# Return stage of the second layer's permuted expert FFN: row loads, bias and scatter-back matmuls

A Trainium2 kernel in raw Bass, reviewed for correctness before it was run.

## The reference

~~~python
import numpy as np
import jax
import jax.numpy as jnp
def _softmax(x, axis=-1):
    return jax.nn.softmax(x, axis=axis)
def _gelu(x):
    return jax.nn.gelu(x, approximate=True)
def _silu(x):
    return jax.nn.silu(x)
def _sigmoid(x):
    return jax.nn.sigmoid(x)
def _layernorm(x, axis=-1, eps=1e-05):
    m = jnp.mean(x, axis=axis, keepdims=True)
    v = jnp.var(x, axis=axis, keepdims=True)
    return (x - m) / jnp.sqrt(v + eps)
def _scatter_add(tgt, idx, src, axis=0):
    return tgt.at[idx].add(src)
def _segment_sum(src, seg, n):
    return jax.ops.segment_sum(src, seg, n)
kernel_name = 'mk_xattn_ffn_d2_seqx_r4_760c85'
def setup_inputs(seed: int=0):
    np.random.seed(seed)
    _w = jnp.asarray
    def _rec_inputs():
        import jax
        import jax.numpy as jnp
        _rk = jax.random.key(seed)
        x = 7.22e-05 + 1 * jax.random.normal(jax.random.fold_in(_rk, 1), (16, 256, 256), jnp.float32)
        _lenS = 256 - jax.random.randint(jax.random.fold_in(_rk, 7), (16,), 0, max(1, 256 // 4) + 1, jnp.int32)
        _lenS2 = 256 - jax.random.randint(jax.random.fold_in(_rk, 8), (16,), 0, max(1, 256 // 4) + 1, jnp.int32)
        _ctx_1024P = jax.random.normal(jax.random.fold_in(_rk, 11), (16, 16, 256), jnp.float32)
        _ctx_1024c = jax.random.dirichlet(jax.random.fold_in(_rk, 511), 0.3 * jnp.ones((16,), jnp.float32), (16, 256))
        _ctx_1024t = jnp.einsum('bsk,bkd->bsd', _ctx_1024c, _ctx_1024P)
        _ctx_1024t = _ctx_1024t * jax.lax.rsqrt(jnp.mean(jnp.square(_ctx_1024t)) + 1e-12) * 0.953939
        ctx_1024 = 4.13588e-05 + 0.999923 * (_ctx_1024t + 0.3 * jax.random.normal(jax.random.fold_in(_rk, 611), (16, 256, 256), jnp.float32))
        return (x, ctx_1024)
    x, ctx_1024 = _rec_inputs()
    def _L0_xattn_setup():
        import jax, jax.numpy as jnp
        import numpy as np
        N_HEAD = 16
        key = jax.random.key(seed)
        ks = jax.random.split(key, 5)
        b, l, d = (4, 512, 256)
        dh = d // N_HEAD
        return {'q': jax.random.normal(ks[0], (b, l, d), dtype=jnp.float32), 'kv': jax.random.normal(ks[1], (b, l, d), dtype=jnp.float32), 'Wq': jax.random.normal(ks[2], (d, d), dtype=jnp.float32) * 0.02, 'Wkv': jax.random.normal(ks[3], (2 * dh, d), dtype=jnp.float32) * 0.02, 'Wc': jax.random.normal(ks[4], (d, d), dtype=jnp.float32) * 0.02}
    _L0_xattn_all = _L0_xattn_setup()
    _L0_xattn_in = {k: v for k, v in _L0_xattn_all.items() if k in ('Wq', 'Wkv', 'Wc')}
    del _L0_xattn_all
    def _L0_ffn_setup():
        import jax, jax.numpy as jnp
        import numpy as np
        E, D, MULT, K = (8, 256, 4, 2)
        B, S = (4, 512)
        H = MULT * D
        key = jax.random.key(seed)
        k0, k1, k2, k3 = jax.random.split(key, 4)
        x = jax.random.normal(k0, (B, S, D), dtype=jnp.float32)
        Wr = jax.random.normal(k1, (E, D), dtype=jnp.float32) * D ** (-0.5)
        W1 = jax.random.normal(k2, (E, D, H), dtype=jnp.float32) * D ** (-0.5)
        b1 = jnp.zeros((E, H), dtype=jnp.float32)
        W2 = jax.random.normal(k3, (E, H, D), dtype=jnp.float32) * H ** (-0.5)
        b2 = jnp.zeros((E, D), dtype=jnp.float32)
        return {'x': x, 'Wr': Wr, 'W1': W1, 'b1': b1, 'W2': W2, 'b2': b2}
    _L0_ffn_all = _L0_ffn_setup()
    _L0_ffn_in = {k: v for k, v in _L0_ffn_all.items() if k in ('Wr', 'W1', 'b1', 'W2', 'b2')}
    del _L0_ffn_all
    def _L1_xattn_setup():
        import jax, jax.numpy as jnp
        import numpy as np
        DIM = 256
        NUM_HEADS = 16
        DIM_HEAD = 64
        INNER = NUM_HEADS * DIM_HEAD
        SCALE = DIM_HEAD ** (-0.5)
        def _layernorm(x, gamma, beta, eps=1e-05):
            mu = jnp.mean(x, axis=-1, keepdims=True)
            var = jnp.mean(jnp.square(x - mu), axis=-1, keepdims=True)
            return (x - mu) * jax.lax.rsqrt(var + eps) * gamma + beta
        key = jax.random.key(seed)
        ks = jax.random.split(key, 8)
        B, SQ, SK = (2, 512, 1024)
        x = jax.random.normal(ks[0], (B, SQ, DIM), dtype=jnp.float32)
        context = jax.random.normal(ks[1], (B, SK, DIM), dtype=jnp.float32)
        ln_gamma = jnp.ones((DIM,), jnp.float32)
        ln_beta = jnp.zeros((DIM,), jnp.float32)
        w_q = jax.random.normal(ks[2], (DIM, INNER), dtype=jnp.float32) / np.sqrt(DIM)
        w_kv = jax.random.normal(ks[3], (DIM, 2 * INNER), dtype=jnp.float32) / np.sqrt(DIM)
        w_out = jax.random.normal(ks[4], (INNER, DIM), dtype=jnp.float32) / np.sqrt(INNER)
        b_out = jnp.zeros((DIM,), jnp.float32)
        gate = jnp.array([0.5], jnp.float32)
        return {'x': x, 'context': context, 'ln_gamma': ln_gamma, 'ln_beta': ln_beta, 'w_q': w_q, 'w_kv': w_kv, 'w_out': w_out, 'b_out': b_out, 'gate': gate}
    _L1_xattn_all = _L1_xattn_setup()
    _L1_xattn_in = {k: v for k, v in _L1_xattn_all.items() if k in ('ln_gamma', 'ln_beta', 'w_q', 'w_kv', 'w_out', 'b_out', 'gate')}
    del _L1_xattn_all
    def _L1_ffn_setup():
        import jax, jax.numpy as jnp
        import numpy as np
        DM, NEXPERTS, SETS, ESIZE = (256, 32, 4, 32)
        B, S = (2, 2048)
        key = jax.random.key(seed)
        ks = jax.random.split(key, 7)
        sc = 0.02
        return {'x': jax.random.normal(ks[0], (B, S, DM), jnp.float32), 'Wc': jax.random.normal(ks[1], (DM, NEXPERTS, SETS), jnp.float32) * sc, 'bc': jax.random.normal(ks[2], (NEXPERTS, SETS), jnp.float32) * sc, 'W1': jax.random.normal(ks[3], (NEXPERTS, SETS, DM, ESIZE), jnp.float32) * sc, 'b1': jax.random.normal(ks[4], (NEXPERTS, SETS, ESIZE), jnp.float32) * sc, 'W2': jax.random.normal(ks[5], (NEXPERTS, SETS, DM, ESIZE), jnp.float32) * sc, 'b2': jax.random.normal(ks[6], (NEXPERTS, SETS, DM), jnp.float32) * sc}
    _L1_ffn_all = _L1_ffn_setup()
    _L1_ffn_in = {k: v for k, v in _L1_ffn_all.items() if k in ('Wc', 'bc', 'W1', 'b1', 'W2', 'b2')}
    del _L1_ffn_all
    return {'x': x, 'ctx_1024': ctx_1024, 'L0_xattn_Wq': _L0_xattn_in['Wq'], 'L0_xattn_Wkv': _L0_xattn_in['Wkv'], 'L0_xattn_Wc': _L0_xattn_in['Wc'], 'L0_ffn_Wr': _L0_ffn_in['Wr'], 'L0_ffn_W1': _L0_ffn_in['W1'], 'L0_ffn_b1': _L0_ffn_in['b1'], 'L0_ffn_W2': _L0_ffn_in['W2'], 'L0_ffn_b2': _L0_ffn_in['b2'], 'L1_xattn_ln_gamma': _L1_xattn_in['ln_gamma'], 'L1_xattn_ln_beta': _L1_xattn_in['ln_beta'], 'L1_xattn_w_q': _L1_xattn_in['w_q'], 'L1_xattn_w_kv': _L1_xattn_in['w_kv'], 'L1_xattn_w_out': _L1_xattn_in['w_out'], 'L1_xattn_b_out': _L1_xattn_in['b_out'], 'L1_xattn_gate': _L1_xattn_in['gate'], 'L1_ffn_Wc': _L1_ffn_in['Wc'], 'L1_ffn_bc': _L1_ffn_in['bc'], 'L1_ffn_W1': _L1_ffn_in['W1'], 'L1_ffn_b1': _L1_ffn_in['b1'], 'L1_ffn_W2': _L1_ffn_in['W2'], 'L1_ffn_b2': _L1_ffn_in['b2']}
def reference(x, ctx_1024, L0_xattn_Wq, L0_xattn_Wkv, L0_xattn_Wc, L0_ffn_Wr, L0_ffn_W1, L0_ffn_b1, L0_ffn_W2, L0_ffn_b2, L1_xattn_ln_gamma, L1_xattn_ln_beta, L1_xattn_w_q, L1_xattn_w_kv, L1_xattn_w_out, L1_xattn_b_out, L1_xattn_gate, L1_ffn_Wc, L1_ffn_bc, L1_ffn_W1, L1_ffn_b1, L1_ffn_W2, L1_ffn_b2):
    import jax
    import jax.numpy as jnp
    def _L0_xattn_ref(q, kv, Wq, Wkv, Wc):
        import jax, jax.numpy as jnp
        import numpy as np
        N_HEAD = 16
        b, l, d = q.shape
        h = N_HEAD
        dh = d // h
        qp = jnp.einsum('bld,ed->ble', q, Wq)
        scores = jnp.einsum('bld,bmd->blm', qp, kv)
        idx = jnp.argmax(scores, axis=-1)
        mem = jnp.take_along_axis(kv, idx[..., None], axis=1)
        mkv = jnp.einsum('bld,ed->ble', mem, Wkv)
        mk, mv = jnp.split(mkv, 2, axis=-1)
        qh = qp.reshape(b, l, h, dh).transpose(0, 2, 1, 3)
        scale = 1.0 / np.sqrt(dh).astype(np.float32)
        logits = jnp.einsum('bhld,bmd->bhlm', qh, mk) * scale
        attn = jax.nn.softmax(logits, axis=-1)
        out = jnp.einsum('bhlm,bmd->bhld', attn, mv)
        out = out.transpose(0, 2, 1, 3).reshape(b, l, d)
        return jnp.einsum('bld,ed->ble', out, Wc)
    def _L0_ffn_ref(x, Wr, W1, b1, W2, b2):
        import jax, jax.numpy as jnp
        import numpy as np
        E, D, MULT, K = (8, 256, 4, 2)
        B, S = (4, 512)
        H = MULT * D
        probs = jax.nn.softmax(jnp.einsum('bsd,ed->bse', x, Wr), axis=-1)
        topv, topi = jax.lax.top_k(probs, K)
        combine = jnp.sum(topv[..., None] * jax.nn.one_hot(topi, E, dtype=x.dtype), axis=2)
        def body(acc, params):
            w1, bb1, w2, bb2, ce = params
            h = jax.nn.gelu(jnp.einsum('bsd,dh->bsh', x, w1) + bb1, approximate=False)
            y = jnp.einsum('bsh,hd->bsd', h, w2) + bb2
            return (acc + ce[..., None] * y, None)
        cE = jnp.moveaxis(combine, -1, 0)
        out, _ = jax.lax.scan(body, jnp.zeros_like(x), (W1, b1, W2, b2, cE))
        return out
    def _L1_xattn_ref(x, context, ln_gamma, ln_beta, w_q, w_kv, w_out, b_out, gate):
        import jax, jax.numpy as jnp
        import numpy as np
        DIM = 256
        NUM_HEADS = 16
        DIM_HEAD = 64
        INNER = NUM_HEADS * DIM_HEAD
        SCALE = DIM_HEAD ** (-0.5)
        def _layernorm(x, gamma, beta, eps=1e-05):
            mu = jnp.mean(x, axis=-1, keepdims=True)
            var = jnp.mean(jnp.square(x - mu), axis=-1, keepdims=True)
            return (x - mu) * jax.lax.rsqrt(var + eps) * gamma + beta
        B, SQ, _ = x.shape
        SK = context.shape[1]
        xn = _layernorm(x, ln_gamma, ln_beta)
        q = (xn @ w_q).reshape(B, SQ, NUM_HEADS, DIM_HEAD)
        kv = context @ w_kv
        k, v = jnp.split(kv, 2, axis=-1)
        k = k.reshape(B, SK, NUM_HEADS, DIM_HEAD)
        v = v.reshape(B, SK, NUM_HEADS, DIM_HEAD)
        scores = jnp.einsum('bqhd,bkhd->bhqk', q * SCALE, k)
        attn = jax.nn.softmax(scores, axis=-1)
        out = jnp.einsum('bhqk,bkhd->bqhd', attn, v).reshape(B, SQ, INNER)
        out = out @ w_out + b_out
        return out * jnp.tanh(gate[0])
    def _L1_ffn_ref(x, Wc, bc, W1, b1, W2, b2):
        import jax, jax.numpy as jnp
        import numpy as np
        DM, NEXPERTS, SETS, ESIZE = (256, 32, 4, 32)
        B, S = (2, 2048)
        b, s, d = x.shape
        g = Wc.shape[1]
        grouped = x.reshape(b, s // g, g, d)
        logits = jnp.einsum('bntd,des->bntes', grouped, Wc) + bc
        tie = jnp.linspace(0.0, 1e-06, g, dtype=x.dtype).reshape(-1, 1, 1)
        logits = logits + tie
        perm = (logits == jnp.max(logits, axis=-3, keepdims=True)).astype(x.dtype)
        permuted = jnp.einsum('bntd,bntes->bnesd', grouped, perm)
        inner = jax.nn.relu(jnp.einsum('bnesd,esdf->bnesf', permuted, W1) + b1)
        result_permuted = jnp.einsum('bnesf,esdf->bnesd', inner, W2) + b2
        result = jnp.einsum('bnesd,bntes->bntd', result_permuted, perm)
        return result.reshape(b, s, d)
    x = x + _L0_xattn_ref(_layernorm(x, axis=-1), ctx_1024, L0_xattn_Wq, L0_xattn_Wkv, L0_xattn_Wc)
    x = x + _L0_ffn_ref(_layernorm(x, axis=-1), L0_ffn_Wr, L0_ffn_W1, L0_ffn_b1, L0_ffn_W2, L0_ffn_b2)
    x = x + _L1_xattn_ref(_layernorm(x, axis=-1), ctx_1024, L1_xattn_ln_gamma, L1_xattn_ln_beta, L1_xattn_w_q, L1_xattn_w_kv, L1_xattn_w_out, L1_xattn_b_out, L1_xattn_gate)
    x = x + _L1_ffn_ref(_layernorm(x, axis=-1), L1_ffn_Wc, L1_ffn_bc, L1_ffn_W1, L1_ffn_b1, L1_ffn_W2, L1_ffn_b2)
    return x
_drawn_inputs = setup_inputs
def setup_inputs(seed=0):
    import zlib
    import numpy as np
    out = dict(_drawn_inputs(seed))
    spreads = {'L0_ffn_b1': (0.0, 0.1),
     'L0_ffn_b2': (0.0, 0.1),
     'L1_xattn_ln_gamma': (1.0, 0.6),
     'L1_xattn_ln_beta': (0.0, 0.666),
     'L1_xattn_b_out': (0.0, 0.1)}
    factors = {'L0_xattn_Wq': 3.024, 'L1_ffn_b1': 8.0}
    for name, (base, spread) in spreads.items():
        noise = np.random.default_rng([zlib.crc32(name.encode()), seed]).standard_normal(out[name].shape)
        drawn = base * np.exp(spread * noise) if base else spread * noise
        out[name] = jnp.asarray(drawn.astype(out[name].dtype))
    for name, factor in factors.items():
        out[name] = (out[name] * factor).astype(out[name].dtype)
    return out
~~~

## The kernel before

This version failed with a semaphore race:

~~~text
SemaphoreRace: PE (I-16528) waits for semaphore $224 d_r20 >= 16, which can be met by Activation (I-28051) (incremented it to 16) and also by Activation (I-28054) (incremented it to 64): on hardware the wait may pass after either.
~~~

Parts that the change does not touch are left out, as marked.

~~~python
from collections import deque
import numpy as np
import concourse.bass as bass
from concourse import mybir
NCONST = 976
TF = 256
NTF = 39
FFN_AT = 60 * 1024
KV_AT = 95 * 1024
WKV_AT = 123 * 1024
W2ROW = 2048 + 256 + 8
U = 128
EPS = 1e-5
class Waits:
    def __init__(self, e):
        self.e, self.passed = e, {}
    def wait_ge(self, sem, n):
        if n > self.passed.get(id(sem), 0):
            self.passed[id(sem)] = n
            self.e.wait_ge(sem, n)
class Chain:
    def __init__(self, sem, w):
# ... lines 23 to 67 left out
def build(nc, A, OUT):
# ... lines 69 to 72 left out
    ALU = mybir.AluOpType
    ACT = mybir.ActivationFunctionType
    AX = mybir.AxisListType
    def sem(name):
        return nc.alloc_semaphore(name)
    base = nc.sbuf_base if isinstance(nc.sbuf_base, int) else nc.sbuf_base()
    keep = Arena(nc, (base + 31) // 32 * 32)
    PS = [nc.alloc_psum_tensor(f"ps{i}", [128, 512], fp32) for i in range(8)]
    xs = nc.dram_tensor("xs_scratch", (NTF * TF, 256), fp32).ap()
    ys = nc.dram_tensor("ys_scratch", (NTF * TF, 256), fp32).ap()
    qd = [nc.dram_tensor(f"q_scratch{i}", (2, 256, 256), fp32).ap() for i in range(2)]
    ctd = nc.dram_tensor("ctx_scratch", (16, 2, 128, 512), fp32).ap()
    kd = nc.dram_tensor("k_scratch", (16, 128, 2048), fp32).ap()
    vd = nc.dram_tensor("v_scratch", (16, 128, 2048), fp32).ap()
    rpd = nc.dram_tensor("rp_scratch", (64, 4, 32, 256), fp32).ap()
    X = keep("X", [128, 32, 256], fp32)
    CST = keep("CST", [128, NCONST], fp32)
# ... lines 90 to 93 left out
    ST = keep("ST", [128, 32, 6], fp32)
    MV = keep("MV", [128, 32, 2], fp32)
    MV2 = keep("MV2", [128, 32, 2], fp32)
    RSTD = keep("RSTD", [128, 32], fp32)
    RSTD2 = keep("RSTD2", [128, 32], fp32)
    LTMP = keep("LTMP", [128, 4, 32], fp32)
    W12 = keep("W12", [128, 2, 32], fp32)
    SLI = keep("SLI", [128, 2, 32], i32)
    WIX = keep("WIX", [128, NTF + 1], i32)
# ... lines 103 to 105 left out
    PAIRS = ((0, 0), (0, 1), (1, 0))
    SB, TB, OB = (0, 1, 2), (3, 4), 5
# ... lines 108 to 148 left out
    class Attn:
        def __init__(self, layer, mem, heads_last):
            L = layer
# ... lines 152 to 204 left out
    WQ = mem("WQ", [128, 2, 256], fp32)
    WKV = mem("WKV", [128, 2, 144], fp32)
    WC = mem("WC", [128, 4, 256], fp32)
    CT = [mem(f"CT{i}", [128, 2, 256], fp32) for i in range(2)]
    XN = mem("XNa", [128, 2, 256], fp32)
    XNT = mem("XNTa", [128, 2, 256], fp32)
    QT = mem("QT", [128, 2, 256], fp32)
    QH = mem("QH", [128, 2, 256], f32r)
    QL = mem("QL", [128, 2, 256], f32r)
    QS = [mem(f"QS{i}", [128, 8, 256], f32r) for i in range(2)]
    CKV = mem("CKV", [128, 2, 144], fp32)
    MX = mem("MX", [128, 2, 8], fp32)
    MI = mem("MI", [128, 2, 8], u32)
    MIF = mem("MIF", [128, 2], fp32)
    OH = mem("OH", [128, 2, 256], fp32)
    OHT = mem("OHT", [128, 2, 256], fp32)
    MKB = [mem(f"MKB{i}", [128, 2, 256], f32r) for i in range(2)]
    MVV = [mem(f"MVV{i}", [128, 2, 32], fp32) for i in range(2)]
    OT = [mem(f"OT{i}", [128, 4, 256], fp32) for i in range(2)]
    ZERO = mem("ZERO", [128, 256], fp32)
    CHL = [[mem(f"CHL{i}{j}", [128, 512], f32r) for j in range(2)] for i in range(2)]
# ... lines 226 to 228 left out
    WS = mem_w("WS", [128, 2, 2048], fp32)
# ... lines 230 to 254 left out
    NSPLIT = nsplit
# ... lines 256 to 508 left out
    XNF = mem("XNF", [128, 32, 256], fp32)
    WR = mem("WR", [128, 2, 8], fp32)
    XT2 = [mem(f"XT2{i}", [128, 2, 256], fp32) for i in range(2)]
    R = {n: mem("R" + n, [128, 32, 8], fp32) for n in ("L", "E", "P", "EQ", "O1", "O2", "C", "T", "I", "J", "SL")}
    r32 = {n: mem("r" + n, [128, 32], fp32) for n in ("mx", "s", "i", "a")}
    CMP = mem("CMP", [128, 8, 16], fp32)
    TL = mem("TL", [128, 8], fp32)
    TI = mem("TI", [128, 8], fp32)
    TJ = mem("TJ", [128, 8], fp32)
    TC = mem("TC", [128, NTF, 8], fp32)
    TE = mem("TE", [128, NTF], fp32)
# ... lines 520 to 527 left out
    CHR = [mem_k(f"CHR{i}", [128, 2, 512], f32r) for i in range(3)]
    KVS = [mem_k(f"KVS{i}", [128, 512], fp32) for i in range(8)]
# ... lines 530 to 538 left out
    KVB = (2, 3, 4, 5, 7)
# ... lines 540 to 545 left out
    def kv_pe(e, w, b):
        w.wait_ge(d_kc[b % 3], 16 * (b // 3 + 1))
        c = [CHR[b % 3][:, j, :].rearrange("p (a b) -> p a b", a=2) for j in range(2)]
        for n in range(8):
            t = 8 * b + n
            M = PS[KVB[t % 5]]
# ... lines 552 to 725 left out
    XR = [mem(f"XR{i}", [128, 2, 256], fp32) for i in range(3)]
    XRP = [[mem(f"XRP{i}{j}", [128, 512], f32r) for j in range(2)] for i in range(2)]
    HF = [mem(f"HF{i}", [128, 512], fp32) for i in range(2)]
    HP = [[mem(f"HP{i}{j}", [128, 8, 256], f32r) for j in range(2)] for i in range(2)]
    YS = [mem(f"YS{i}", [128, 2, 256], fp32) for i in range(2)]
    BB = [mem(f"BB{i}", [128, 256], fp32) for i in range(2)]
# ... lines 732 to 877 left out
    GY = [mem(f"GY{i}", [128, 256], fp32) for i in range(4)]
# ... lines 879 to 881 left out
    GB = mem("GB", [128, 2, 2], fp32)
    BO = mem("BO", [128, 256], fp32)
    TG = mem("TG", [128, 2], fp32)
    KS = mem("KS", [128, 2048], fp32)
    XNP = [mem(f"XNP{i}", [128, 2, 256], f32r) for i in range(2)]
# ... lines 887 to 889 left out
    WT = [mem(f"WT{i}", [128, 2048], fp32) for i in range(2)]
# ... lines 891 to 1060 left out
    def act_l1(e, w):
# ... lines 1062 to 1066 left out
        w.wait_ge(d_w0_w1, 96)
        e.activation(TG[:, 1:2], TG[:, 0:1], ACT.Tanh).then_inc(s_tanh, 1)
        for s in seq1:
            step, n = s[0], s[1]
            if step == "e":
                a1.exp_act(e, w, n)
            elif step == "t":
                a1.turn_act(e, w, n, n - 3)
            elif step == "q":
                M, _, _ = m1(s)
                w.wait_ge(s_qm1, 4 * n + s[2] + 1)
                w.wait_ge(a1.s_sc, keys_read(n, s[2]))
                e.activation(flat(Q1[0][:, 2 * s[2]:2 * s[2] + 2, :]), M[:, :], ACT.Copy).then_inc(s_qh, 1)
            elif step == "kk":
                w.wait_ge(d_kl, 16 * (n + 1))
                w.wait_ge(a1.s_sc, keys_read(n, s[2]))
                e.activation(flat(K1[0][:, 2 * s[2]:2 * s[2] + 2, :]), KS[:, 512 * s[2]:512 * s[2] + 512], ACT.Copy).then_inc(s_kh, 1)
    def pool_l1(e, w):
        def c_gather(b):
            w.wait_ge(s_ca, 4 * b)
            for n in range(4):
                e.indirect_dma_start(
                    out=GY[n][:, :], out_offset=None, in_=ys[:, :],
                    in_offset=bass.IndirectOffsetOnAxis(ap=SLI[:, n % 2, 2 * b + n // 2:2 * b + n // 2 + 1], axis=0)).then_inc(d_gy[n], 16)
        c_gather(0)
        newton_pool(e, w, stat1["a", 0], 0, 2, RSTD)
        c_gather(1)
        newton_pool(e, w, stat1["m", 0], 0, 2, RSTD2)
        for s in seq1:
            step, n = s[0], s[1]
            if step == "g":
                a1.norm_pool(e, w, n)
            elif step == "ca":
                newton_pool(e, w, stat1["a", n], 2 * n, 2, RSTD)
            elif step == "cm":
                newton_pool(e, w, stat1["m", n], 2 * n, 2, RSTD2)
            elif step == "cg":
                c_gather(n)
            elif step == "o" and s[2] == 1:
                newton_pool(e, w, stat1["o", n], 2 * n, 2, RSTD)
            elif step == "p1b":
                w.wait_ge(s_xh, n + 1)
                e.tensor_tensor(flat(XNP[1][:, :, :]), flat(XN1[:, :, :]), flat(XNP[0][:, :, :]).bitcast(fp32),
                                ALU.subtract).then_inc(s_xs, 1)
            elif step == "kk":
                hi, lo = (flat(z[:, 2 * s[2]:2 * s[2] + 2, :]) for z in K1)
                w.wait_ge(s_kh, 4 * n + s[2] + 1)
                e.tensor_tensor(lo, KS[:, 512 * s[2]:512 * s[2] + 512], hi.bitcast(fp32), ALU.subtract).then_inc(s_kl, 1)
    def sp_l1(e, w):
        e.dma_start(GB[:, :, :], A["gb"]).then_inc(d_w0_w1, 16)
        e.dma_start(BO[:, :], A["bo"].to_broadcast([128, 256])).then_inc(d_w0_w1, 16)
        e.dma_start(TG[:, 0:1], A["gate"].to_broadcast([128, 1])).then_inc(d_w0_w1, 16)
        e.dma_start(KS[:, :], kd[0]).then_inc(d_kl, 16)
        for i in range(2):
            e.dma_start(WT[i][:, :].rearrange("p (a b) -> p a b", a=2 + 6 * i), A["w1o" if i else "w1q"]).then_inc(d_wt[i], 16)
        for s in seq1:
            step, n = s[0], s[1]
            if step == "kk" and s[2] == 3 and n + 1 < 16:
                w.wait_ge(s_kl, 4 * n + 4)
                e.dma_start(KS[:, :], kd[n + 1]).then_inc(d_kl, 16)
            elif step == "v":
                w.wait_ge(s_wl, 4)
                w.wait_ge(a1.s_pv, 8 * (n - 1))
                e.dma_start(flat(V1[n % 2][:, :, :]), vd[n]).then_inc(d_vl[n % 2], 16)
    mem = Arena(nc, base1)
    PMT = mem("PMT", [128, 4096], fp32)
    B2 = mem("B2", [128, 256], fp32)
    WC1 = mem("WC1", [128, 2, 128], fp32)
    BC1 = mem("BC1", [128, 1], fp32)
    B1 = mem("B1", [128, 32], fp32)
    GM3 = mem("GM3", [128, 8], fp32)
    INT = mem("INT", [128, 32, 64], fp32)
    WF2 = [mem(f"WF2{i}", [128, 8, 256], fp32) for i in range(2)]
    RP = [mem(f"RP{i}", [128, 2, 4, 256], fp32) for i in range(2)]
    px_at = mem.at
    PX = mem("PX", [128, 2, 128, 64], fp32)
    wf1_at = mem.at
    WF1 = [mem(f"WF1{i}", [128, 2, 8, 4, 32], fp32) for i in range(2)]
    X3 = [mem(f"X3{i}", [128, 2, 256], fp32) for i in range(2)]
    X3P = [[mem(f"X3P{i}{j}", [128, 2, 256], f32r) for j in range(2)] for i in range(3)]
    X3T = [mem(f"X3T{i}", [128, 2, 256], fp32) for i in range(2)]
    LT3 = mem("LT3", [128, 256], fp32)
    PBT = [mem(f"PBT{i}", [128, 2, 128], f32r) for i in range(2)]
    RL = mem("RL", [128, 8, 64], fp32)
    R2B = Arena(nc, px_at)("R2B", [128, 64, 256], fp32)
    mem = Arena(nc, wf1_at)
    R2 = [mem(f"R2{i}", [128, 8, 256], fp32) for i in range(4)]
    XO = [mem(f"XO{i}", [128, 2, 256], fp32) for i in range(4)]
    d_wf1, d_wf2 = d_x_wf1[0:2], d_x_wf1[2:4]
    d_b1 = sem("d_b1")
    d_rp = [sem(f"d_rp{i}") for i in range(2)]
    d_r2 = [sem(f"d_r2{i}") for i in range(4)]
    d_out = [sem(f"d_out{i}") for i in range(4)]
    s_x3, s_x3p, s_x3t, s_x3e, s_lg3 = sem("x3"), sem("x3split"), sem("x3T"), sem("x3evict"), sem("logits3")
    s_pm, s_pt3, s_pb, s_ga, s_px = sem("perm"), sem("permT"), sem("permtok"), sem("gathermm"), sem("px")
    s_u3, s_in, s_dm, s_ed, s_ea, s_rm, s_xo = (sem(n) for n in (
        "upmm3", "inner3", "downmm3", "rp_dve", "rp_act", "returnmm", "xout"))
    DVE_BANKS = (3, 2)
    def rp_done(w, hf, g, r):
        nd = DVE_BANKS[hf]
        if r < nd:
            w.wait_ge(s_ed, (0, 24)[hf] + nd * g + r + 1)
        else:
            w.wait_ge(s_ea, (0, 8)[hf] + (4 - nd) * g + r - nd + 1)
    def pe_perm(e, w):
        def up(hf):
            w.wait_ge(s_px, 32 * (hf + 1))
            for c in range(4):
                w.wait_ge(d_wf1[c % 2], 16 + 16 * (2 * hf + c // 2 + 1))
                if hf:
                    rp_done(w, 0, 7, c)
                for q in range(8):
                    for cc in range(2):
                        for r in range(4):
                            m = e.matmul(PS[4 + c][32 * r:32 * r + 32, q * 64:q * 64 + 64],
                                         WF1[c % 2][:, cc, q, r, :], PX[:, cc, 32 * r + 8 * c + q, :],
                                         start=(cc == 0), stop=(cc == 1))
                m.then_inc(s_u3, 1)
        def down(hf, g):
            c = g // 2
            w.wait_ge(s_in, 8 * hf + 8)
            w.wait_ge(d_wf2[c % 2], 16 + 16 * (2 * hf + c // 2 + 1))
            for r in range(4):
                if hf == 0:
                    w.wait_ge(s_px, 4 * (8 + g) + r + 1)
                elif g:
                    rp_done(w, 1, g - 1, r)
            for jj in range(2):
                for par in range(2):
                    q = 4 * g + 2 * jj + par
                    for r in range(4):
                        m = e.matmul(PS[4 + r][64 * par:64 * par + 64, 256 * jj:256 * jj + 256],
                                     INT[32 * r:32 * r + 32, q, :], WF2[c % 2][32 * r:32 * r + 32, q % 8, :],
                                     start=True, stop=True)
            m.then_inc(s_dm, 1)
        for n in range(19):
            b = n - 2
            if 0 <= b < 16:
                w.wait_ge(s_pm, 3 * b + 3)
                for lt in range(2):
                    m = e.transpose(PS[2 + b % 2][:, 256 + lt * 128:384 + lt * 128],
                                    PMT[:, b * 256 + lt * 128:b * 256 + lt * 128 + 128], ident)
                m.then_inc(s_pt3, 1)
            b = n - 1
            if 0 <= b < 16:
                w.wait_ge(d_ws_wr_wc1, 64)
                w.wait_ge(s_x3e, b + 1)
                w.wait_ge(s_pb, b - 1)
                for cc in range(2):
                    m = e.matmul(PS[2 + b % 2][:, 0:256], WC1[:, cc, :], X3T[b % 2][:, cc, :], start=(cc == 0), stop=(cc == 1))
                m.then_inc(s_lg3, 1)
            b = n
            if b < 16:
                w.wait_ge(s_x3, b + 1)
                w.wait_ge(s_x3e, b - 1)
                for cc in range(2):
                    for lt in range(2):
                        m = e.transpose(PS[b % 2][:, cc * 256 + lt * 128:cc * 256 + lt * 128 + 128],
                                        X3[b % 2][:, lt, cc * 128:cc * 128 + 128], ident)
                m.then_inc(s_x3t, 1)
            b = n - 3
            if b >= 0:
                w.wait_ge(s_pb, b + 1)
                w.wait_ge(s_x3p, 2 * b + 2)
                for k in range(4):
                    w.wait_ge(s_px, 4 * b + k - 3)
                    if b == 8:
                        w.wait_ge(s_in, 2 * k + 1)
                    elif b > 8:
                        rp_done(w, 0, b - 9, k)
                for lt in range(2):
                    for cc in range(2):
                        for i in range(2):
                            for k in range(4):
                                c0 = (2 * lt + cc) * 128
                                m = e.matmul(PS[4 + k][:, c0:c0 + 128], X3P[b % 3][i][32 * k:32 * k + 32, lt, cc * 128:cc * 128 + 128],
                                             PBT[b % 2][32 * k:32 * k + 32, lt, :], start=(i == 0), stop=(i == 1))
                m.then_inc(s_ga, 1)
                if b >= 8:
                    down(0, b - 8)
                if b % 8 == 7:
                    up(b // 8)
        for g in range(8):
            down(1, g)
        def bias(b):
            w.wait_ge(d_b1, 32)
            w.wait_ge(s_xo, b - 7)
            if b < 8 and b >= 4:
                rp_done(w, 1, 7, b - 4)
            for lt in range(2):
                e.matmul(PS[b % 8][:, lt * 256:lt * 256 + 256], PMT[:, b * 256 + lt * 128:b * 256 + lt * 128 + 128], B2[:, :],
                         start=True, stop=True, skip_group_check=True)
        for hf in range(2):
            for b in range(8 * hf, 8 * hf + 8):
                bias(b)
            for b in range(8 * hf, 8 * hf + 8):
                if hf:
                    w.wait_ge(d_rp[0], rp_sent(14))
                    w.wait_ge(d_rp[1], rp_sent(15))
                else:
                    w.wait_ge(d_r2[b % 4], 16 * (b // 4 + 1))
                for lt in range(2):
                    for n in range(4):
                        tok = b * 256 + lt * 128 + 32 * n
                        m = e.matmul(PS[b % 8][32 * n:32 * n + 32, lt * 256:lt * 256 + 256], PMT[:, tok:tok + 32],
                                     R2B[:, (b - 8) * 8 + 4 * lt + n, :] if hf else R2[b % 4][:, 4 * lt + n, :],
                                     start=False, stop=True, skip_group_check=True)
                m.then_inc(s_rm, 1)
    def dve_perm(e, w):
        c = Chain(s_pm, w)
        ci = Chain(s_in, w)
        def up(hf):
            for q8 in range(4):
                ci.hold()
                w.wait_ge(d_b1, 32)
                w.wait_ge(s_u3, 4 * hf + q8 + 1)
                e.tensor_tensor(RL[:, :, :], PS[4 + q8][:, :].rearrange("p (q n) -> p q n", q=8),
                                B1[:, 8 * q8:8 * q8 + 8].unsqueeze(2).to_broadcast([128, 8, 64]), ALU.add).then_inc(s_in, ci.up())
                ci.hold()
                w.wait_ge(s_dm, 8 * hf)
                e.tensor_scalar(INT[:, 8 * q8:8 * q8 + 8, :], RL[:, :, :], 0.0, None, ALU.max).then_inc(s_in, ci.up())
        def down(hf, g):
            n = 8 * hf + g
            w.wait_ge(s_dm, n + 1)
            if n >= 2:
                w.wait_ge(d_rp[n % 2], rp_sent(n - 2))
            for r in range(DVE_BANKS[hf]):
                e.tensor_copy(RP[n % 2][:, :, r, :], PS[4 + r][:, :].rearrange("p (j d) -> p j d", j=2)).then_inc(s_ed, 1)
        for n in range(19):
            b = n
            if b < 16:
                w.wait_ge(s_nw, newton_done(stat1["o", b]))
                w.wait_ge(s_x3t, b - 1)
                w.wait_ge(s_x3p, 2 * (b - 1))
                for lt in range(2):
                    i = normal(e, X3[b % 2][:, lt, :], X[:, 2 * b + lt, :], 2 * b + lt, MV, RSTD)
                i.then_inc(s_x3, 1)
            b = n - 2
            if 0 <= b < 16:
                w.wait_ge(s_pt3, b + 1)
                w.wait_ge(s_ga, b - 1)
                e.tensor_copy(flat(PBT[b % 2][:, :, :]), PS[2 + b % 2][:, 256:512]).then_inc(s_pb, 1)
            b = n - 1
            if 0 <= b < 16:
                lv = LT3[:, :].rearrange("p (n t) -> p n t", t=32)
                pv = PMT[:, b * 256:b * 256 + 256].rearrange("p (n t) -> p n t", t=32)
                c.hold()
                w.wait_ge(d_ws_wr_wc1, 64)
                w.wait_ge(s_lg3, b + 1)
                e.scalar_tensor_tensor(LT3[:, :], PS[2 + b % 2][:, 0:256], BC1[:, :], tie, ALU.add, ALU.add).then_inc(s_pm, c.up())
                c.hold()
                e.tensor_reduce(GM3[:, :], lv, AX.X, ALU.max).then_inc(s_pm, c.up())
                c.hold()
                e.tensor_tensor(pv, lv, GM3[:, :].unsqueeze(2).to_broadcast([128, 8, 32]), ALU.is_equal).then_inc(s_pm, c.up())
            b = n - 3
            if b >= 8:
                down(0, b - 8)
            if b >= 0 and b % 8 == 7:
                up(b // 8)
        for g in range(8):
            down(1, g)
        for b in range(16):
            w.wait_ge(s_rm, b + 1)
            w.wait_ge(d_out[b % 4], 16 * (b // 4))
            e.tensor_tensor(flat(XO[b % 4][:, :, :]), flat(X[:, 2 * b:2 * b + 2, :]), PS[b % 8][:, :], ALU.add).then_inc(s_xo, 1)
    def rp_sent(n):
        k = n // 2 + 1
        return 16 * (4 * min(k, 4) + 16 * max(k - 4, 0))
    def act_perm(e, w):
        def down(hf, g):
            n = 8 * hf + g
            w.wait_ge(s_dm, n + 1)
            if n >= 2:
                w.wait_ge(d_rp[n % 2], rp_sent(n - 2))
            for r in range(DVE_BANKS[hf], 4):
                e.activation(RP[n % 2][:, :, r, :], PS[4 + r][:, :].rearrange("p (j d) -> p j d", j=2), ACT.Copy).then_inc(s_ea, 1)
        def r_load(b):
            w.wait_ge(s_rm, b - 3)
            for r in range(4):
                e.dma_start(R2[b % 4][32 * r:32 * r + 32, :, :], rpd[8 * b:8 * b + 8, r].rearrange("n q d -> q n d")).then_inc(d_r2[b % 4], 16)
        for n in range(19):
            b = n
            if b < 16:
                w.wait_ge(s_x3t, b + 1)
                w.wait_ge(s_lg3, b - 1)
                e.activation(flat(X3T[b % 2][:, :, :]), PS[b % 2][:, :], ACT.Copy).then_inc(s_x3e, 1)
            b = n - 3
            if b >= 0:
                for k in range(4):
                    n0 = 8 * b % 64 + k
                    w.wait_ge(s_ga, b + 1)
                    w.wait_ge(s_u3, 4 * (b // 8))
                    for lt in range(2):
                        m = e.activation(PX[:, :, :, n0 + 4 * lt], PS[4 + k][:, 256 * lt:256 * lt + 256].rearrange("p (c s) -> p c s", c=2), ACT.Copy)
                    m.then_inc(s_px, 1)
                if b >= 8:
                    down(0, b - 8)
        for i in range(2):
            w.wait_ge(d_rp[i], rp_sent(6 + i))
        w.wait_ge(s_u3, 8)
        w.wait_ge(s_in, 16)
        for b in range(4):
            r_load(b)
        for g in range(8):
            down(1, g)
        for b in range(4, 8):
            r_load(b)
    def pool_perm(e, w):
        for b in range(16):
            x, hi, lo = (flat(z[:, :, :]) for z in (X3[b % 2], *X3P[b % 3]))
            w.wait_ge(s_x3, b + 1)
            w.wait_ge(s_ga, b - 2)
            e.tensor_copy(hi, x).then_inc(s_x3p, 1)
            w.wait_ge(s_x3p, 2 * b + 1)
            e.tensor_tensor(lo, x, hi.bitcast(fp32), ALU.subtract).then_inc(s_x3p, 1)
    def sp_perm(e, w):
        def load_wf1(m):
            w.wait_ge(s_u3, m - 1)
            e.dma_start(WF1[m % 2][:, :, :, :, :], A["wf1"][m % 4]).then_inc(d_wf1[m % 2], 16)
        def load_wf2(m):
            w.wait_ge(s_dm, 2 * (m - 1))
            e.dma_start(WF2[m % 2][:, :, :], A["wf2"][:, 8 * (m % 4):8 * (m % 4) + 8, :]).then_inc(d_wf2[m % 2], 16)
        e.dma_start(WC1[:, :, :], A["wc1"]).then_inc(d_ws_wr_wc1, 16)
        e.dma_start(BC1[:, :], A["bc1"]).then_inc(d_ws_wr_wc1, 16)
        e.dma_start(B1[:, :], A["b1_1"]).then_inc(d_b1, 16)
        e.dma_start(B2[:, :], A["b2_1"]).then_inc(d_b1, 16)
        for m in range(2):
            load_wf1(m)
            load_wf2(m)
        for m in range(2, 6):
            load_wf1(m)
        for g in range(8):
            for r in range(4):
                rp_done(w, 0, g, r)
            for par in range(2):
                for jj in range(2):
                    e.dma_start(rpd[:, :, 4 * g + 2 * jj + par, :], RP[g % 2][64 * par:64 * par + 64, jj, :, :]).then_inc(d_rp[g % 2], 16)
            if g % 2:
                load_wf2(2 + g // 2)
        for m in range(6, 8):
            load_wf1(m)
        for g in range(8):
            for r in range(4):
                rp_done(w, 1, g, r)
            for r in range(4):
                for par in range(2):
                    for jj in range(2):
                        p = 32 * r + 4 * g + 2 * jj + par
                        e.dma_start(R2B[p:p + 1, :, :], RP[g % 2][64 * par:64 * par + 64, jj, r, :]).then_inc(d_rp[g % 2], 16)
            if g in (1, 3):
                load_wf2(6 + g // 2)
        for b in range(16):
            w.wait_ge(s_xo, b + 1)
            e.dma_start(o_v[:, 2 * b:2 * b + 2, :], XO[b % 4][:, :, :]).then_inc(d_out[b % 4], 16)
        for j in range(4):
            w.wait_ge(d_out[j], 16 * 4)
    with nc.Block() as block:
        @block.tensor
        def _(e):
            w = Waits(e)
            pe_l0(e, w)
            phase_end(e, w, 1)
            pe_route(e, w)
            phase_end(e, w, 2)
            pe_ffn(e, w)
            phase_end(e, w, 3)
            pe_l1(e, w)
            phase_end(e, w, 4)
            pe_perm(e, w)
        @block.vector
        def _(e):
            w = Waits(e)
            dve_l0(e, w)
            phase_end(e, w, 1)
            dve_route(e, w)
            phase_end(e, w, 2)
            dve_ffn(e, w)
            phase_end(e, w, 3)
            dve_l1(e, w)
            phase_end(e, w, 4)
            dve_perm(e, w)
        @block.scalar
        def _(e):
            w = Waits(e)
            act_l0(e, w)
            phase_end(e, w, 1)
            act_route(e, w)
            phase_end(e, w, 2)
            act_ffn(e, w)
            phase_end(e, w, 3)
            act_l1(e, w)
            phase_end(e, w, 4)
            act_perm(e, w)
        @block.gpsimd
        def _(e):
            w = Waits(e)
            pool_l0(e, w)
            phase_end(e, w, 1)
            pool_route(e, w)
            phase_end(e, w, 2)
            pool_ffn(e, w)
# ... lines 1468 to 1483 left out
def constants():
# ... lines 1485 to 1496 left out
    c[:, 720:976] = np.tile(np.linspace(0.0, 1e-6, 32, dtype=np.float32), 8)
    return c
def layout(i):
# ... lines 1500 to 1510 left out
    return {
# ... lines 1512 to 1515 left out
        "wkv0": half(np.concatenate([np.tile(kv[:, 0:16], (1, 8)), kv[:, 16:32]], axis=1)),
# ... lines 1517 to 1534 left out
def kernel(**inputs):
# ... lines 1536 to 1539 left out
    aps = {n: nc.dram_tensor("in_" + n, a.shape, mybir.dt.from_np(a.dtype), kind="ExternalInput").ap()
           for n, a in arrays.items()}
    out = nc.dram_tensor("out", (4096, 256), mybir.dt.float32, kind="ExternalOutput").ap()
# ... lines 1543 to 1546 left out
~~~

## The change

The last phase sends each expert's result rows back to their tokens. For the first half of the groups, ScalarE issues four DMAs per block, one per 32-partition strip, from `rpd` into a ring of four `R2` tiles. TensorE puts the `B2` bias into eight PSUM banks ahead of time, then accumulates `PMT` times the returned rows onto it. The change makes TensorE's wait on `d_r2` count all four loads of a block, 64 per use of a slot, so the matmuls start only when the whole tile has landed.

~~~diff
--- before.py
+++ after.py
@@ -1263,9 +1263,9 @@
                 if hf:
                     w.wait_ge(d_rp[0], rp_sent(14))
                     w.wait_ge(d_rp[1], rp_sent(15))
                 else:
-                    w.wait_ge(d_r2[b % 4], 16 * (b // 4 + 1))
+                    w.wait_ge(d_r2[b % 4], 64 * (b // 4 + 1))
                 for lt in range(2):
                     for n in range(4):
                         tok = b * 256 + lt * 128 + 32 * n
                         m = e.matmul(PS[b % 8][32 * n:32 * n + 32, lt * 256:lt * 256 + 256], PMT[:, tok:tok + 32],
~~~

## The check

The check is the build for the chip, then a run in the instruction-level simulator with its race detector on. The run must end, and the outputs must be finite and agree with the reference within bounds. The ways it can end:

A. it passes
B. a data race: two accesses to the same memory (SBUF, PSUM or DRAM) that nothing orders, a PSUM bank conflict among them
C. a semaphore race: a wait that different increments can meet, or an increment or clear that is not ordered with a wait and can change what the wait sees
D. deadlock or hang: instructions wait on each other for ever, whether the build finds the cycle, the simulator stops, or the run times out
E. NaN or inf turns up in an output or on the way
F. wrong values: finite, but they differ from the reference by more than the check allows
G. a read of memory that was never written or still holds another tile's data, or an access out of bounds
H. the build refuses the kernel: no space, an operand or instruction that the hardware rules do not allow, or a check of the builder such as low-precision accumulation
I. the chip stops the program with an error

## The review, before the run

**The changed wait.** `r_load(b)` issues four DMAs on `d_r2[b % 4]`, each adding 16. Slot j therefore stands at 64 after block j and at 128 after block j+4. The wait `64 * (b // 4 + 1)` asks for 64 for b = 0..3 and 128 for b = 4..7. No proper subset of the four DMAs reaches either figure. Second-round loads wait `s_rm >= b - 3`, and that `s_rm` increment follows TensorE's first-round wait on the same slot, so they cannot feed it. The reported semaphore race is closed.

**Deadlock.** ScalarE issues loads 0..3 before `down(1, g)` and loads 4..7 after it. TensorE finishes `down(1, 7)`, then `bias(0..7)`, then block 0, which releases load 4. There is no cycle.

**R2 overlay.** `R2` covers `WF1`, `X3` and `X3P`. ScalarE first waits `s_u3 >= 8`, `s_in >= 16` and, earlier, `s_ga >= 16`, so all readers are finished. `XO` covers `X3T`, `LT3`, `PBT` and part of `RL`. It is written only after `s_rm`, which lies behind all of them.

**rpd and R2B.** `rp_sent(6)` and `rp_sent(7)` are both 256, which is four rounds of four DMAs. `rp_sent(14)` and `rp_sent(15)` are both 1280, which is 256 + 4·16·16. Second-half sends need ScalarE's `down(1, g)`, which comes after its 256 waits. `R2B` overwrites `PX` only after `down(1, g)`, behind `up(1)`.

**Weight rings.** `load_wf1(m)` waits `s_u3 >= m - 1` and `load_wf2(m)` waits `s_dm >= 2(m - 1)`. Both match the last reader of the slot.

**Banks.** Banks 0..3 are free by `s_x3e`, `s_pb` and `s_pm`. Banks 4..7 are free by `rp_done(w, 1, 7, b - 4)`, and the second half by `s_xo >= b - 7`. No collision was found.

**Indices.** The expert row is 32r + q in `rpd`, `R2` and `R2B`. The group is 8b + 4·lt + k in `PX` and in the final matmul. These agree.

**Output.** `d_out` counts 16 per use and 64 at the end, which is consistent.

**Least trusted: `bias(b)`.** It issues two matmuls into one bank, for lt = 0 (columns 0..255) and lt = 1 (columns 256..511). Both carry `start=True, stop=True, skip_group_check=True`. The row matmuls come later, with `start=False`, for both halves.

The Trainium skill's PSUM page says a starting matmul clears the written-bits of the whole 2 KiB bank on every quadrant it writes, not only on its own columns. Each bias output spans all 128 partitions, so the sequence in one bank is:

- lt = 0 start: columns 0..255 hold the bias, bits set.
- lt = 1 start: all bits of the bank cleared, then bits set on columns 256..511 only.
- Row matmuls for lt = 0, `start=False`: bits are clear, so they overwrite and the bias is lost.
- Row matmuls for lt = 1: bits are set, so they add correctly.

This happens for all 16 blocks, so half the tokens lose their `B2` term. `skip_group_check` does not change the accumulation. The safe form is `start=(lt == 0)`, or running each half's bias directly before its own row matmuls.

**Size of the error.** `b2` has spread 0.02 and a token is picked by about four (expert, set) pairs on average. The lost term is about 0.04 per element on half the tokens, with larger outliers. The returned rows themselves are of similar size, and the output is of order one. The result is finite but some percent off, probably beyond the bounds. It would pass only if the simulator clears bits more narrowly than a bank, or if the bounds are loose.

The previous run stopped at the race, so this stage's values were never compared. The earlier phases are mostly not shown.

Chances: A 27%, B 4%, C 5%, D 2%, E 1%, F 58%, G 1%, H 1%, I 1%.

Forecast: F

## The result

The version gave wrong values.

~~~text
output 0 (16, 256, 256): relative error 2.597e-02 (under 2e-2 is asked for); farthest at (7, 63, 23): 1.224501609802246 for 0.9758217930793762
~~~

## The repair

A later version passed the same check. Against the failing version:

~~~diff
--- before.py
+++ after.py
@@ -1249,19 +1249,19 @@
         for g in range(8):
             down(1, g)
         def bias(b):
             w.wait_ge(d_b1, 32)
             w.wait_ge(s_xo, b - 7)
             if b < 8 and b >= 4:
                 rp_done(w, 1, 7, b - 4)
             for lt in range(2):
                 e.matmul(PS[b % 8][:, lt * 256:lt * 256 + 256], PMT[:, b * 256 + lt * 128:b * 256 + lt * 128 + 128], B2[:, :],
-                         start=True, stop=True, skip_group_check=True)
+                         start=(lt == 0), stop=True, skip_group_check=True)
         for hf in range(2):
             for b in range(8 * hf, 8 * hf + 8):
                 bias(b)
             for b in range(8 * hf, 8 * hf + 8):
                 if hf:
                     w.wait_ge(d_rp[0], rp_sent(14))
                     w.wait_ge(d_rp[1], rp_sent(15))
                 else:
                     w.wait_ge(d_r2[b % 4], 64 * (b // 4 + 1))
~~~

## Why

**The fault.** It lies in `bias(b)` and was already there before the `d_r2` change. The loop `for lt in range(2):` issues two matmuls into one bank, `PS[b % 8]`. The first covers columns 0..255 and the second covers columns 256..511. Both carry `start=True, stop=True, skip_group_check=True`. The returned rows are added afterwards by matmuls with `start=False`.

The Trainium skill's PSUM page states that a starting matmul clears the written-bits of the whole 2 KiB bank on every quadrant it writes. It clears no data. A bias output spans 128 partitions, so it reaches all four quadrants. The order of events in one bank is:

1. Bias, lt = 0: all bits are cleared, the bias is written to columns 0..255, and their bits are set.
2. Bias, lt = 1: all bits are cleared again, then set on columns 256..511 only. The data in columns 0..255 stays.
3. Row matmuls, lt = 0, `start=False`: the bits are clear, so they overwrite and the bias is gone.
4. Row matmuls, lt = 1: the bits are set, so they add correctly.

`bias` runs for b = 0..15, so the lt = 0 half of every block loses its `B2` term. VectorE then adds the bank to `X`, and finite but wrong values leave the kernel.

**The message.** The farthest point is (7, 63, 23). By the column index `b * 256 + lt * 128`, row 63 of sequence 7 is block 7, lt = 0, which is the damaged half. The definition of `o_v` is left out, so this rests on tokens leaving in that order.

Each of the 128 (expert, set) pairs picks one of 32 tokens, about four pairs per token, and `b2` has spread 0.02. The mean square of the lost term is about 4·0.0004 on half the tokens, or 0.028 RMS over the output. If the reported 2.597e-02 is a ratio of norms, that fits an output RMS near 1.09. How the tool defines the error is not shown. The largest difference, 0.249, fits a token picked by rather more than four pairs.

**The repair.** The one changed line is `start=(lt == 0), stop=True, skip_group_check=True)`. The lt = 0 matmul still clears the whole bank. The lt = 1 matmul follows it in TensorE's order, finds the bits of columns 256..511 clear, overwrites whatever an earlier use left there, and sets their bits. All 512 columns then have their bits set, and both halves accumulate. This cures the arithmetic and hides nothing: `skip_group_check=True` was there before and after, and the values now agree.

The two runs also show that the simulator clears bits beyond the columns written. Had it cleared only the columns written, the failing version would have kept its bias.

**Unrelated lines.** The wait `64 * (b // 4 + 1)` on `d_r2` answers the earlier semaphore race. That race was not reported again, and the wait is unchanged in the version that passed. It let the run reach the comparison but did not cause the wrong values.

## On a chip

Yes, taking `start=True` as the skill's first-matmul flag: the PSUM page says that on trn2 such a matmul clears the bits of the whole bank on the quadrants written, and that the chip raises no error when one group clears another's bits. The lt = 0 half would silently lose its bias there too. No run on a chip is shown.

## The review in hindsight

The review forecast F and named the cause. The deciding step was to follow the written-bits through the bank instead of treating the two column halves as independent: "lt = 1 start: all bits of the bank cleared, then bits set on columns 256..511 only." Its first suggested form, `start=(lt == 0)`, is the repair that passed. Its other suggestion, running each half's bias directly before its own row matmuls, is not run.

Closing the changed wait first was also useful. Counting 64 per slot use showed that the reported race was gone, and left attention free for code whose values the failed run had not compared.

The size estimate, 0.04 per element on half the tokens, was sound, and the reported error was about 1.3 times the bound, so the large share left for A was fair. One remark, "The returned rows themselves are of similar size", had no arithmetic behind it, and the result does not confirm it. The forecast did not depend on it.

## What to carry to other kernels

When several matmuls fill different columns of one PSUM bank and later ones accumulate onto them, check, quadrant by quadrant, that no matmul with the start flag comes between a fill and the matmuls that accumulate onto it, and that each fill either finds the bits of its own columns clear or carries the flag itself. List the written-bits after each instruction, because a start clears bits across the bank and not just on its own columns. A `skip_group_check=True` marks a place to do this by hand. When a fix clears a race, the code behind it may be compared for the first time, so review that code as if it were new.
